# Quantised transformer block with grouped self- and cross-attention and gated feed-forward

A Trainium2 kernel in raw Bass, and a series of changes to it. Each change is traced through the code, then its result is given.

The kernel runs a transformer block over four blocks of 512 tokens: layer norm, quantised inputs, grouped self- and cross-attention, an output projection and a gated feed-forward part. Five instruction streams share named SBUF buffers and PSUM banks: SyncE issues loads, stores and transposing DMAs, TensorE does the matmuls, ScalarE the activations and high parts, VectorE the statistics, residual parts and quantisation, and GpSimd the powers and some subtractions. At the start, weight chunks arrive in the two slots of `w_raw`, are scaled in place, and are split by `weight_hi` on ScalarE and `weight_lo` on VectorE into a high and a low part. Nothing is synchronised automatically: every order between engines, and most orders within one engine, rest on counted semaphores such as `w_step`, `w_scaled`, `w_hi_done`, `ln_z` and `x_loaded`.

## The inputs

The reference program's inputs, by name, type and shape:

~~~text
x: float32 [4, 512, 512]
ctx_2048: float32 [4, 512, 512]
L0_xattn_ln_w: float32 [512]
L0_xattn_ln_b: float32 [512]
L0_xattn_wq: float32 [2048, 512]
L0_xattn_wq_scale: float32 []
L0_xattn_q_in_scale: float32 [512]
L0_xattn_wqx: float32 [2048, 512]
L0_xattn_wqx_scale: float32 []
L0_xattn_qx_in_scale: float32 [512]
L0_xattn_wk: float32 [1024, 512]
L0_xattn_wk_scale: float32 []
L0_xattn_k_in_scale: float32 [512]
L0_xattn_wv: float32 [1024, 512]
L0_xattn_wv_scale: float32 []
L0_xattn_v_in_scale: float32 [512]
L0_xattn_w_kv_x: float32 [2048, 512]
L0_xattn_qln_w: float32 [128]
L0_xattn_qln_b: float32 [128]
L0_xattn_kln_w: float32 [128]
L0_xattn_kln_b: float32 [128]
L0_xattn_qxln_w: float32 [128]
L0_xattn_qxln_b: float32 [128]
L0_xattn_kxln_w: float32 [128]
L0_xattn_kxln_b: float32 [128]
L0_xattn_wproj: float32 [512, 4096]
L0_xattn_proj_w_scale: float32 []
L0_xattn_proj_in_scale: float32 []
L0_xattn_proj_smooth: float32 [4096]
L0_ffn_wq_gate: int32 [1408, 512]
L0_ffn_s_gate: float32 [1408]
L0_ffn_wq_up: int32 [1408, 512]
L0_ffn_s_up: float32 [1408]
L0_ffn_wq_down: int32 [512, 1408]
L0_ffn_s_down: float32 [512]
~~~

## The kernel

This version passes the check below. Parts that the changes do not touch are left out, as marked.

~~~python
import itertools
from contextlib import ExitStack
import numpy as np
import concourse.bass as bass
from concourse import mybir
F32 = mybir.dt.float32
BF16 = mybir.dt.bfloat16
I16 = mybir.dt.int16
I32 = mybir.dt.int32
ALU = mybir.AluOpType
ACT = mybir.ActivationFunctionType
AX_X = mybir.AxisListType.X
P = 128
B, T, DM = 4, 512, 512
NTOK = B * T
G, D = 8, 128
HPG = 2
NH = G * HPG
CH = DM // P
TT = T // P
HID = 1408
HC = HID // P
SETS = 4
GW = 8 * D
WP_HALF = 2 * NH // 2
HEADS = 2 * HPG
UNITS = HEADS * TT
TILES = 2 * TT
EPS = 1e-5
FP8_MAX = 448.0
ZERO_POINT = 128.0
EXPONENT = 0x7F80
MIN_BINADE = 2.0 ** -6
KEEP4 = 24.0
MAX_BINADE = 256.0
PP_BUFS = 4
PT_BUFS = 4
FREE = 1
W_FREE = 2
QUANT_STEPS = 4
WP_CASTS, FFN_CASTS = 4, 5
COLS = {}
# ... lines 43 to 46 left out
NCOLS = sum(n for _, n in COLS.values())
def block_kernel(nc, x, ctx_t, w_group, w_proj, w_ffn, cols, s_down, out):
# ... lines 49 to 52 left out
    heads_dram = nc.dram_tensor("quantised_heads", (B, G, P, HEADS * T), BF16, kind="Internal").ap()
    packed = nc.dram_tensor("packed_weights", (P, (G * HEADS + HC) * DM + CH * 2 * HID), BF16, kind="Internal").ap()
    smooth_dram = nc.dram_tensor("inverse_smooth", (G, HEADS * D), F32, kind="Internal").ap()
    stack = ExitStack()
    with stack:
        def sb(name, shape, dt):
            return stack.enter_context(nc.sbuf_tensor(name, shape, dt))
        def psum(name):
            return stack.enter_context(nc.psum_tensor(name, [P, 512], F32))
        def sem(name):
            return stack.enter_context(nc.semaphore(name))
# ... lines 64 to 71 left out
        ident = sb("ident", [P, P], F32)
        col = sb("col", [P, NCOLS], F32)
        wscale = sb("wscale", [P, CH * 8], F32)
        qscaled = sb("qscaled", [P, 6], F32)
        pscale = sb("pscale", [P, 1], F32)
        centre = sb("centre", [P, 8], F32)
        minus_half = sb("minus_half", [P, TT], F32)
        stats = sb("stats", [P, TT, 6], F32)
        moments = sb("moments", [P, TT, 2], F32)
        spread = sb("spread", [P, TT], F32)
        neg_mean = sb("neg_mean", [P, TT], F32)
        rstd = sb("rstd", [P, TT], F32)
        shift = sb("shift", [P, TT], F32)
        w_sum = sb("w_sum", [P, 8], F32)
        w_mean = sb("w_mean", [P, 8], F32)
        w_shift = sb("w_shift", [P, 2 * 8], F32)
        wcentre = sb("wcentre", [P, CH * 8], F32)
        neg_max = sb("neg_max", [P, 4], F32)
        r_sum = sb("r_sum", [P, 4], F32)
        sq_sum = sb("sq_sum", [P, 2, 4], F32)
        head_rstd = sb("head_rstd", [P, 2, 4], F32)
        class Carve:
            def __init__(self, region):
                self.region, self.at = region, 0
            def __call__(self, shape, dt):
                n = int(np.prod(shape)) * (2 if dt in (F32, I32) else 1)
                v = self.region[:, self.at:self.at + n]
                self.at += n
                if dt != BF16:
                    v = v.bitcast(dt)
                if len(shape) == 1:
                    return v
                names = "abcde"[:len(shape)]
                return v.rearrange(f"p ({' '.join(names)}) -> p {' '.join(names)}",
                                   **{k: s for k, s in zip(names[1:], shape[1:])})
        def c_(name, i=0, n=1):
            at = COLS[name][0] + i
            return col[:, at:at + n]
        RB = (SETS + 2) * CH * T
        PART, PAR = CH * GW, 2 * CH * GW
# ... lines 112 to 117 left out
        W_FIRST = B * RB
        def w_par(par, at, n):
            start = W_FIRST + PAR + at
            return wide[:, bass.ds(start - par * PAR, n)]
        def home(at):
            carve = Carve(wide)
            carve.at = at
            return carve
# ... lines 126 to 138 left out
        def ctx_in(b):
            return ctx_raw[:] if b < 2 else x_in[:, b % 2]
        def wp_rows(r, n):
            half, at = divmod(r, WP_HALF)
            return (wp_high if half else wp_low)[:, at:at + n]
# ... lines 144 to 179 left out
        IN_BANKS = [*ps_o, ps_y]
        ps_up = ps_o
        EARLY_BANKS = [*ps_pj, ps_qt]
        OUT_BANKS = [*EARLY_BANKS, ps_s[1]]
        START_BANKS = [*ps_pj, *ps_s]
        def raw(c):
            return w_raw[:, bass.ds((c % 2) * GW, GW)]
        waited_act = sem("waited_act")
        waited_dve = sem("waited_dve")
        waited_sp = sem("waited_sp")
        smooth_in = sem("smooth_in")
        smooth_inverted = sem("smooth_inverted")
        smooth_out = sem("smooth_out")
        cols_in = sem("cols_in")
        ident_zero = sem("ident_zero")
        ones_set = sem("ones_set")
        const_ready = sem("const_ready")
        scales_ready = sem("scales_ready")
        wcentre_set = sem("wcentre_set")
        first_x = [sem(f"first_x{tt}") for tt in range(TT)]
        x_loaded = [sem(f"x_loaded{i}") for i in range(2)]
        ctx_loaded = sem("ctx_loaded")
        ctx_hi_done = sem("ctx_hi_done")
        ctx_lo_done = sem("ctx_lo_done")
        ln_step = sem("ln_step")
        ln_var = sem("ln_var")
        ln_pow = sem("ln_pow")
        ln_rstd = sem("ln_rstd")
        ln_z = sem("ln_z")
        zt_done = sem("zt_done")
        in_scaled = sem("in_scaled")
        quant_step = sem("quant_step")
        xq_done = sem("xq_done")
        w_loaded = sem("w_loaded")
        w_half = [sem(f"w_half{i}") for i in range(2)]
        w_step = sem("w_step")
        w_scaled = sem("w_scaled")
        first_scaled = sem("first_scaled")
        w_hi_done = sem("w_hi_done")
        w_ready = sem("w_ready")
        proj_done = sem("proj_done")
        sq_done = sem("sq_done")
        vhi_done = sem("vhi_done")
        vlo_done = sem("vlo_done")
        red_done = sem("red_done")
        rstd_done = sem("rstd_done")
        qn_done = sem("qn_done")
# ... lines 227 to 263 left out
        hhi_done = sem("hhi_done")
        hlo_done = sem("hlo_done")
        down_done = sem("down_done")
        scaled_done = sem("scaled_done")
        out_ready = sem("out_ready")
        out_stored = [sem(f"out_stored{i}") for i in range(2)]
        LN_STEPS = 2 * TT
        ACT_FIRST = 2
        CTX_DIRECT = 2
        CTX_SLOTS = (2, 2, 3, 3, 4, 4, 5, 5)
        def ctx_pieces(b):
            return b + 1 if b < CTX_DIRECT else CTX_DIRECT + CH * (b - CTX_DIRECT + 1)
        GU_AT = G * HEADS * DM
        WD_AT = GU_AT + CH * 2 * HID
        WP_PIECES = G * HEADS // 2
        WD_PIECES = -(-HC // 2)
        WP_CUT = GU_AT // WP_CASTS
        FFN_CUT = -(-(CH * 2 * HID + HC * DM) // FFN_CASTS)
        SLOTS = B * UNITS
        GROUP_TILES = B * TILES
        GROUP_HEADS = B * HEADS
        MAX_LAG, EXP_LAG, LO_LAG, TURN_LAG = 1, 1, 1, 3
        PV_LAG, Y_LAG, HEAD_LAG, STORE_LAG = 5, 6, 10, 12
        SQ_LAG, VAR_LAG, QN_LAG = 1, 1, 2
        QT_SLOTS = (10, 12, 14)
        QK_LAG, FULL_LAG, REST_LAG = 0, 1, 3
        QUANT_LAG, QUANT_END_LAG = 6, 9
        SCALE_CUTS = (0, 1, 4, 5, 7)
        FIRST_PREP = {"sums": (2, 10, 22, 31), "scale0": (6, 14, 26, 38), "scale1": (6, 14, 26, 38),
                      "scale2": (7, 15, 27, 39), "scale3": (7, 15, 27, 39), "hi0": (9, 17, 32, 41),
                      "hi1": (9, 17, 32, 41), "lo": (11, 19, 35, 43)}
        PREP = {"sums": 3, "scale0": 6, "scale1": 7, "scale2": 10, "scale3": 11, "hi0": 12, "hi1": 13, "lo": 15}
        PREP_BASE = (-20, -4, 12, 28)
        EARLY_LOADS, HALF_STEP = 2, 2
        LOAD_BASE = (-32, -16, 0, 16)
        FIRST_LOADS = {CH + 2: 16, CH + 3: 24, 2 * CH: 40}
        SMOOTH_SLOT = 36
        UNIT_FREE = PV_LAG
        TAIL = 4 + STORE_LAG
        HEADS_FIRST, HEADS_PIECES = SLOTS - UNITS + 3, 2 * G
        CLIP_FIRST = HEADS_FIRST + 1
        OUT_FIRST = HEADS_FIRST + 2
        NEXT_HEADS, NEXT_CLIP = SLOTS + 3, SLOTS + 7
        SUM_SLOTS = (SLOTS + 6, SLOTS + 6, SLOTS + 8)
        NEXT_CUTS = (0, 22, 26, G * HEADS)
        EARLY_TILES, OUT_PAIR, DRAIN_STEP, THIRD_LAG = 3, HEADS // 2, 16, 4
        TAIL_SLOTS = [0, 1, 3, 4, 6, 7, 9, 10, 12, 13, 15, 16, 18, 19, 21, 22]
        TAIL_SLOTS += [24, 25, 27, 28, 30, 31, 33, 34, 36, 37, 39, 40, 42, 43, 45]
        TAIL_SLOTS += [SLOTS + 6 + n for n in range(WD_PIECES)]
        OFFSET_LAG = 6
        X_FIRST = WP_PIECES + CH * 2 * HID // GW
        X_DONE = X_FIRST + TT
# ... lines 316 to 325 left out
        def slots(last):
            return range(SLOTS + (TAIL if last else 0))
        def unit_at(slot, lag, first):
            u = slot - lag
            return [u] if u < SLOTS and (u >= 0 or not first) else []
        def head_at(slot, lag, first):
            u = slot - lag - (TT - 1)
            return [u // TT] if u % TT == 0 and u < SLOTS and (u >= 0 or not first) else []
        def tile_at(slot, lag, first, last):
            k, odd = divmod(slot - lag - 1, 2)
            n = GROUP_TILES - TILES if last else GROUP_TILES
            return [k] if not odd and k < n and (k >= 0 or not first) else []
        def turn_at(slot, lag, first, last):
            n = GROUP_TILES // TT - (2 if last else 0)
            at = [divmod(slot - lag - first_slot, 2 * TT) for first_slot in QT_SLOTS]
            return [(q, j) for j, (q, rest) in enumerate(at) if rest == 0 and q < n and (q >= 0 or not first)]
        def prep_at(g, slot, step):
            at = SLOTS * g + slot
            found = [CH + c for c in range(CH) if at == FIRST_PREP[step][c]]
            return found + [CH * t + c for t in range(2, G) for c in range(CH)
                            if at == SLOTS * (t - 1) + PREP_BASE[c] + PREP[step]]
        def load_at(n):
            return FIRST_LOADS.get(n, SLOTS * (n // CH - 1) + LOAD_BASE[n % CH])
        def tile_place(k):
            return (k // TILES + 1) % 2, k % TILES
        START_TURN = TT + 1
        def pieces_until(b):
            return CH + 2 * b
        def at_start(t):
            return isinstance(t, int) and t < TILES
        HEAD_OF_TURN = (2, 0, 1)
        GROUP_TURNS = 3 * GROUP_TILES // TT
        def quad_place(q):
            return (q // 2 + 1) % 2, q % 2
        def smooth_rows_of(group_index, head):
            return rsmooth[:, bass.ds((group_index % 2) * (HEADS * D) + head * D, D)]
        def tile_bank(i, t):
            return START_BANKS[i % len(START_BANKS)] if at_start(t) else ps_pj[i % 2]
# ... lines 364 to 376 left out
        def home_free(n):
            if n < WP_PIECES // 2:
                return GROUP_TILES * (G - 1)
            if n < WP_PIECES or X_FIRST <= n < X_DONE:
                return GROUP_TILES * (G - 1) + TILES
            if n < X_FIRST:
                return GROUP_TILES * (G - 1) + 2 * TILES
            return GROUP_TILES * (G - 1) + 3 * TILES
        def tail_waits(n):
            return [(tail_in[0], 16 * ((n + 1) // 2)), (tail_in[1], 16 * (n // 2))]
        block = stack.enter_context(nc.Block())
        @block.sync
        def _(sp):
            for first in (w_loaded, heads_stored, *out_stored):
                sp.sem_inc(first, 16 * FREE)
            sp.dma_start(col[:], cols).then_inc(cols_in, 16)
            def load_x(b):
                if b >= 2:
                    sp.wait_ge(ln_z, b - 1)
                sp.dma_start(x_in[:, b % 2], x_tiles[b]).then_inc(x_loaded[b % 2], 16)
            def load_weights(c):
                sp.wait_ge(w_loaded, 16 * (c + FREE))
                sp.wait_ge(w_ready, c - 1 + W_FREE)
                sp.dma_start(raw(c), wg_chunks[0, c]).then_inc(w_loaded, 16)
            def load_ctx(b):
                if 1 <= b < CTX_DIRECT:
                    sp.wait_ge(ctx_lo_done, b)
                if b >= CTX_DIRECT:
                    sp.wait_ge(ln_z, b + 1)
                    sp.wait_ge(ctx_loaded, 16 * b)
                sp.dma_start(ctx_in(b), ctx_chunks[:, :, b * T:(b + 1) * T]).then_inc(ctx_loaded, 16)
            for tt in range(TT):
                sp.dma_start(x_in[:, 0, tt], x_tiles[0][:, tt]).then_inc(first_x[tt], 16)
            load_weights(0)
            load_x(1)
            load_weights(1)
            load_ctx(0)
            sp.wait_ge(smooth_inverted, 1)
            sp.dma_start(smooth_dram.rearrange("g (q n) -> (g q) n", n=G * HEADS), inv_smooth[:]).then_inc(smooth_out, 16)
            load_x(2)
            load_weights(2)
            sp.wait_ge(smooth_out, 16)
            sp.dma_start(rsmooth[:, 0:HEADS * D], smooth_dram[0].partition_broadcast(P)).then_inc(smooth_in, 16)
            load_x(3)
            load_weights(3)
            for b in range(1, B):
                load_ctx(b)
            def load_half(n, half):
                if n > CH:
                    sp.wait_ge(w_half[half], 16 * (n - CH))
                sp.wait_ge(w_ready, n - 1 + W_FREE)
                at = slice(half * (GW // 2), (half + 1) * (GW // 2))
                sp.dma_start(raw(n)[:, at], wg_chunks[n // CH, n % CH][:, at]).then_inc(w_half[half], 16)
            for n in range(CH, CH + EARLY_LOADS):
# ... lines 431 to 450 left out
            def load_next_heads(half):
                if half == 0:
                    sp.wait_ge(heads_stored, 16 * (GROUP_HEADS * (G - 1) + 2 * HEADS + FREE))
                for i in range(G // 2):
                    q = half * (G // 2) + i
                    sp.dma_start(early_heads[:, q], heads_dram[1, q].rearrange("p (h t) -> p h t", h=HEADS)[:, :, 0:P])\
                        .then_inc(early_in[q], 16)
            def group(g, first, last):
                for slot in slots(last):
                    for u in unit_at(slot, TURN_LAG, first):
                        sp.wait_ge(plo_done, SLOTS * g + u + 1)
                        sp.sem_inc(waited_sp, 1)
                        if not first or u >= PT_BUFS:
                            sp.wait_ge(pv_done, SLOTS * g + u - PT_BUFS + 1)
                            sp.sem_inc(waited_sp, 1)
                        sp.dma_start_transpose(pt[:, u % PT_BUFS], pp[:, u % PP_BUFS].rearrange("p h t -> p (h t)"))\
                            .then_inc(pt_landed[u % PT_BUFS], 16)
# ... lines 468 to 480 left out
                    for H in head_at(slot, HEAD_LAG, first):
                        sp.wait_ge(heads_done, GROUP_HEADS * g + H + 1)
                        sp.sem_inc(waited_sp, 1)
                        if not first or H >= HEADS:
                            sp.wait_ge(heads_stored, 16 * (GROUP_HEADS * g + H - HEADS + 1 + FREE))
                            sp.sem_inc(waited_sp, 1)
                        sp.dma_start_transpose(heads_t[:, H % HEADS].rearrange("p (q s) -> p q s", s=P), heads_n[:, H % 2])\
                            .then_inc(turned[H % 2], 16)
# ... lines 489 to 498 left out
            def store(b, tt):
                sp.wait_ge(out_ready, TT * b + tt + 1)
                dst = out_tiles[b, tt] if isinstance(b, int) else out_tiles[bass.ds(b, 1), tt].rearrange("o p d -> (o p) d")
                sp.dma_start(dst, y_out[:, tt % 2]).then_inc(out_stored[tt % 2], 16)
            sp.wait_ge(heads_stored, 16 * (GROUP_HEADS * G + FREE))
            with sp.Fori(1, B) as b:
# ... lines 505 to 507 left out
                sp.wait_ge(x1_done, TT * b)
                sp.dma_start(x_res[:], x_tiles[bass.ds(b, 1)].rearrange("o p t d -> (o p) t d")).then_inc(x_back, 16)
                for tt in range(TT):
                    store(b - 1, tt)
# ... lines 512 to 516 left out
        def _(pe):
            mm, tr = nc.tensor.matmul, nc.tensor.transpose
            pe.wait_ge(const_ready, 1)
            def turn_in(b, c):
                n = CH * b + c
                if c == 0:
                    pe.wait_ge(ln_z, b + 1)
                if n >= len(IN_BANKS):
                    pe.wait_ge(in_scaled, n + 1 - len(IN_BANKS))
                for tt in range(TT):
                    last = tr(IN_BANKS[n % len(IN_BANKS)][:, tt * P:(tt + 1) * P], z2[:, tt, c * P:(c + 1) * P], ident[:])
                last.then_inc(zt_done, 1)
# ... lines 529 to 531 left out
            def w_at(par, part, c, at, n):
                start = part * PART + c * GW + at
                return w_par(par, start, n)
            def project(b, i, half, par, t):
# ... lines 536 to 538 left out
                if half == 0 and at_start(t):
                    if t >= len(START_BANKS):
                        pe.wait_ge(qn_done, t + 1 - len(START_BANKS))
                elif half == 0:
                    pe.wait_ge(qn_done, t - 1)
# ... lines 544 to 559 left out
            def out_matmul(bank, tt, f):
                last = mm(bank[:], heads_in[:, f // HEADS, f % HEADS, tt * P:(tt + 1) * P], wp_rows(f, 1)[:, 0],
                          start=(f == 0), stop=(f == G * HEADS - 1))
                if f == G * HEADS - 1:
                    last.then_inc(pj_done, 1)
# ... lines 565 to 650 left out
            def out_projection(b, done=0):
                pe.wait_ge(clipped, HEADS_PIECES + b)
                for tt in range(done, TT):
                    if tt >= 2:
                        pe.wait_ge(x1_done, TT * b + tt - 1)
                    for f in range(G * HEADS):
                        out_matmul(ps_s[tt % 2], tt, f)
# ... lines 658 to 710 left out
                gate_up(b)
            feed_forward(1, 1)
            with pe.Fori(2, B) as b:
                feed_forward(b)
            for tt in range(TT):
                down(B - 1, tt, False)
        @block.scalar
        def _(act):
            a = nc.scalar.activation
            def weight_scale(c, scaled=w_scaled):
                act.wait_ge(w_step, 2 * (c + 1))
                for h in range(7):
                    head = raw(c)[:, h * D:(h + 1) * D]
                    at = 8 * (c % 2) + h
                    last = a(head, head, ACT.Identity, scale=wscale[:, 8 * c + h:8 * c + h + 1], bias=w_shift[:, at:at + 1])
                last.then_inc(scaled, 1)
            def weight_hi(par, c, count, half=None):
                act.wait_ge(w_scaled, count)
                act.sem_inc(waited_act, 1)
                at, end = (half * GW // 2, (half + 1) * GW // 2) if half is not None else (0, GW)
                done = a(w_par(par, c * GW + at, end - at), raw(c)[:, at:end], ACT.Copy)
                if half != 0:
                    done.then_inc(w_hi_done, 1)
            act.wait_ge(scales_ready, 1)
            def scale_in(b, c):
                n = CH * b + c
                act.wait_ge(zt_done, n + 1)
                for s in range(SETS):
                    k = s * CH + c
                    last = a(xq[b][:, s, c], IN_BANKS[n % len(IN_BANKS)][:], ACT.Identity,
                             scale=ln_scale[:, k:k + 1], bias=ln_bias[:, k:k + 1])
                last.then_inc(in_scaled, 1)
            def normalise(b):
                act.wait_ge(ln_rstd, b + 1)
                act.wait_ge(zt_done, CH * b)
                for tt in range(TT):
                    last = a(z2[:, tt], x_in[:, b % 2, tt], ACT.Identity, scale=rstd[:, tt:tt + 1], bias=shift[:, tt:tt + 1])
                last.then_inc(ln_z, 1)
            def ctx_part(b):
                act.wait_ge(ctx_loaded, 16 * (b + 1))
                a(ctx_hi[b][:], ctx_in(b), ACT.Copy).then_inc(ctx_hi_done, 1)
            weight_scale(0, first_scaled)
            scale_in(0, 0)
            scale_in(0, 1)
            act.wait_ge(first_scaled, 1)
            weight_hi(0, 0, 1)
            scale_in(0, 2)
            weight_hi(0, 1, 2)
            scale_in(0, 3)
            normalise(1)
            ctx_part(0)
            for c in range(CH):
                scale_in(1, c)
            weight_scale(2)
            weight_hi(0, 2, 3)
            normalise(2)
            scale_in(2, 0)
            weight_scale(3)
            weight_hi(0, 3, 4)
            for c in range(1, CH):
                scale_in(2, c)
            def squares(i, t):
                act.wait_ge(proj_done, t + 1)
                act.wait_ge(red_done, t)
                a(sq[:, :, 0:D], tile_bank(i, t)[:, 0:3 * D].rearrange("p (h d) -> p h d", h=3), ACT.Square).then_inc(sq_done, 1)
            def v_part(b, i, t):
                a(v_hi[:, b % 2, i // TT, i % TT, 0:D], tile_bank(i, t)[:, 3 * D:4 * D], ACT.Copy).then_inc(vhi_done, 1)
            def head_norm(i, t, turns):
                act.wait_ge(vlo_done, t + 1)
                act.wait_ge(rstd_done, t + 1)
                if not isinstance(t, int) or t >= TILES:
                    act.wait_ge(qt_done, turns)
                for h in range(3):
                    hs = slice(h * D, (h + 1) * D)
                    last = a(qn[:, i, hs], tile_bank(i, t)[:, hs], ACT.Copy, scale=head_rstd[:, i % 2, h:h + 1])
                last.then_inc(qn_done, 1)
            def qk_columns(q, j):
                cross = q % 2
                if j == 0:
                    return qscaled[:, 4 + cross:5 + cross], c_("kxln_b") if cross else c_("kln_b")
                return qscaled[:, 2 * cross:2 * cross + 1], qscaled[:, 2 * cross + 1:2 * cross + 2]
            def qk_high(q, j, n):
                act.wait_ge(qt_done, n + 1)
                b, cross = quad_place(q)
                w, bias = qk_columns(q, j)
                a(qk_hi[:, b, cross, HEAD_OF_TURN[j]], ps_qt[:], ACT.Identity, bias=bias, scale=w)
            def qk_whole(q, j, n):
                if not isinstance(n, int) or n >= 2:
                    act.wait_ge(qklo_done, n - 1)
                w, bias = qk_columns(q, j)
                a(qk_full[:, (q + j) % 2], ps_qt[:], ACT.Identity, bias=bias, scale=w).then_inc(full_done, 1)
            def qk_part(q, j, n):
                qk_high(q, j, n)
                qk_whole(q, j, n)
# ... lines 805 to 821 left out
            ctx_part(3)
            act.wait_ge(xq_done, pieces_until(B - 1))
            act.wait_ge(ctx_lo_done, CTX_DIRECT)
            def group(g, first, last):
                for slot in slots(last):
# ... lines 827 to 833 left out
                    for half in range(2):
                        for n in prep_at(g, slot, f"hi{half}"):
                            if n == CH and half == 0:
                                act.wait_ge(ctx_lo_done, ctx_pieces(2))
                            weight_hi(n // CH % 2, n % CH, n + 1, half)
                    for u in unit_at(slot, EXP_LAG, first):
                        act.wait_ge(max_done, SLOTS * g + u + 1)
                        if not first or u >= 2:
                            act.wait_ge(plo_done, SLOTS * g + u - 1)
                        a(p_exp[:, u % 2], ps_s[u % 2][:], ACT.Exp, bias=neg_max[:, u % 4:u % 4 + 1])
                        if not first or u >= PP_BUFS:
                            act.wait_ge(pt_landed[u % PT_BUFS], 16 * SLOTS // PT_BUFS * g + 16 * (u // PT_BUFS))
                        a(pp[:, u % PP_BUFS, 0], ps_s[u % 2][:], ACT.Exp, bias=neg_max[:, u % 4:u % 4 + 1])\
                            .then_inc(exp_done, 1)
# ... lines 848 to 853 left out
            def finish(b):
                for tt in range(TT):
                    act.wait_ge(z3t_done, TT * b + tt + 1)
                    a(zt_hi[:, :, tt * P:(tt + 1) * P], ps_zt[tt % 2].rearrange("p (c t) -> p c t", c=CH), ACT.Copy)\
                        .then_inc(zthi_done, 1)
                def h_part(m):
                    act.wait_ge(hid_done, HC * b + m + 1)
                    a(h_hi[:, m], hid[:, m % 2], ACT.Copy).then_inc(hhi_done, 1)
                for m in range(HC):
                    act.wait_ge(gate_done, HC * b + m + 1)
                    if m >= 2:
                        act.wait_ge(hid_done, HC * b + m - 1)
                    a(silu[:, m % 2], ps_pj[m % 2][:], ACT.Silu, scale=c_("s_gate", m)).then_inc(silu_done, 1)
                    if m >= 1:
# ... lines 868 to 872 left out
        def _(pool):
            nc.gpsimd.memset(ident[:], 0.0).then_inc(ident_zero, 1)
            pool.wait_ge(ident_zero, 1)
            nc.gpsimd.affine_select(out=ident[:], in_=ident[:], compare_op=ALU.not_equal, fill=1.0, base=0,
                                    pattern=[[-1, P]], channel_multiplier=1).then_inc(const_ready, 1)
            nc.gpsimd.memset(minus_half[:], -0.5).then_inc(const_ready, 1)
            tt_ = nc.gpsimd.tensor_tensor
            def power(n):
                pool.wait_ge(ln_var, n + 1)
                return tt_(rstd[:], spread[:], minus_half[:, 0:TT], ALU.pow)
            def cast(n):
# ... lines 884 to 890 left out
                nc.gpsimd.dma_start(dst, src).then_inc(cast_out[n], 16)
            pool.wait_ge(const_ready, 2)
            power(0).then_inc(ln_rstd, 1)
            for b in range(1, B):
# ... lines 895 to 902 left out
            def head_power(i, t):
                pool.wait_ge(red_done, t + 1)
                tt_(head_rstd[:, i % 2, 0:3], sq_sum[:, i % 2, 0:3], minus_half[:, 0:3], ALU.pow).then_inc(rstd_done, 1)
            def qk_rest(q, j, n):
                pool.wait_ge(full_done, n + 1)
                b, cross = quad_place(q)
                h = HEAD_OF_TURN[j]
                tt_(qk_lo[:, b, cross, h], qk_full[:, (q + j) % 2], qk_hi[:, b, cross, h], ALU.subtract)\
                    .then_inc(qklo_done, 1)
# ... lines 912 to 929 left out
            with pool.Fori(0, B) as b:
                power(B + b).then_inc(ln_rstd, 1)
                for m in range(HC):
                    pool.wait_ge(hhi_done, HC * b + m + 1)
                    tt_(h_lo[:, m], hid[:, m % 2], h_hi[:, m], ALU.subtract).then_inc(hlo_done, 1)
        @block.vector
        def _(dve):
            v = nc.vector
            dve.sem_inc(w_ready, W_FREE)
            dve.sem_inc(w_scaled, 1)
            dve.sem_inc(y_done, UNIT_FREE)
            v.memset(v_hi[:, :, :, :, D:D + 2].rearrange("p a b c n -> p (a b c) n"), 1.0)
            v.memset(centre[:], 1.0 / D).then_inc(ones_set, 1)
            dve.wait_ge(ones_set, 1)
            dve.wait_ge(cols_in, 16)
            v.reciprocal(rscale, c_("in_scale", 0, SETS * CH)).then_inc(ones_set, 1)
            v.reciprocal(inv_smooth[:], c_("smooth", 0, G * HEADS)).then_inc(smooth_inverted, 1)
            v.tensor_tensor(pscale[:], c_("proj_in"), c_("proj_w"), ALU.mult)
            for k, (name, factor) in enumerate((("qln_w", 1.0), ("qln_b", D ** -0.5), ("qxln_w", 1.0), ("qxln_b", D ** -0.5),
# ... lines 949 to 955 left out
            dve.wait_ge(ones_set, 3)
            for s in range(SETS):
                sets = slice(s * CH, (s + 1) * CH)
                v.tensor_tensor(ln_scale[:, sets], c_("ln_w", 0, CH), rscale[:, sets], ALU.mult)
                v.tensor_tensor(ln_bias[:, sets], c_("ln_b", 0, CH), rscale[:, sets], ALU.mult)
            for k, s in ((0, 0), (1, 0), (2, 2), (3, 3), (4, 1), (5, 1)):
                last = v.tensor_scalar(wscale[:].rearrange("p (c k) -> p c k", k=8)[:, :, k], c_("in_scale", s * CH, CH),
                                       c_("w_scale", s), None, ALU.mult)
            last.then_inc(scales_ready, 1)
            dve.wait_ge(scales_ready, 1)
            for c in (0, *range(ACT_FIRST, CH)):
                v.scalar_tensor_tensor(wcentre[:, 8 * c:8 * c + 8], wscale[:, 8 * c:8 * c + 8], -1.0, centre[:],
                                       ALU.mult, ALU.mult).then_inc(wcentre_set, 1)
            def weight_sums(c, count):
                if count <= CH:
                    dve.wait_ge(w_loaded, 16 * (count + FREE))
                else:
                    for loaded in w_half:
                        dve.wait_ge(loaded, 16 * (count - CH))
                v.tensor_reduce(w_sum[:].rearrange("p (s k) -> p s k", s=2)[:, :, 0:3],
                                raw(c).rearrange("p (s k d) -> p s k d", s=2, k=4)[:, :, 0:3], AX_X, ALU.add).then_inc(w_step, 1)
                dve.wait_ge(w_step, 2 * count - 1)
                v.tensor_tensor(w_mean[:], w_sum[:], centre[:], ALU.mult).then_inc(w_step, 1)
            def weight_scale(c, piece, count):
                if piece == 0:
                    dve.wait_ge(w_step, 2 * count)
                for k in range(SCALE_CUTS[piece], SCALE_CUTS[piece + 1]):
                    head = raw(c)[:, k * D:(k + 1) * D]
                    last = v.tensor_scalar(head, head, w_mean[:, k:k + 1], wscale[:, 8 * c + k:8 * c + k + 1],
                                           ALU.subtract, ALU.mult)
                if piece == len(SCALE_CUTS) - 2:
                    last.then_inc(w_scaled, 1)
            def weight_lo(par, c, count):
                dve.wait_ge(w_hi_done, count)
                hi = w_par(par, c * GW, GW)
                lo = w_par(par, c * GW + PART, GW)
                v.tensor_tensor(lo, raw(c), hi, ALU.subtract).then_inc(w_ready, 1)
            def ln_stats(src):
                for tt in range(TT):
                    v.bn_stats(stats[:, tt], src(tt)).then_inc(ln_step, 1)
            def ln_moments(n):
                dve.wait_ge(ln_step, LN_STEPS * n + TT)
                dve.sem_inc(waited_dve, 1)
                for tt in range(TT):
                    v.bn_aggr(moments[:, tt], stats[:, tt]).then_inc(ln_step, 1)
                dve.wait_ge(ln_step, LN_STEPS * (n + 1))
            def ln_variance(n):
                v.tensor_scalar(spread[:], moments[:, :, 1], EPS, None, ALU.add).then_inc(ln_var, 1)
            def ln_twice_variance(n):
                if n >= 1:
                    dve.wait_ge(ln_rstd, n)
                v.tensor_scalar(neg_mean[:], moments[:, :, 0], -1.0, None, ALU.mult)
                v.tensor_scalar(spread[:], moments[:, :, 1], 1.0 + EPS, EPS * EPS, ALU.mult, ALU.add).then_inc(ln_var, 1)
            def ln_apply(n, src, dst):
                dve.wait_ge(ln_rstd, n + 1)
                for tt in range(TT):
                    last = v.tensor_scalar(dst[:, tt], src(tt), moments[:, tt, 0:1], rstd[:, tt:tt + 1],
                                           ALU.subtract, ALU.mult)
                last.then_inc(ln_z, 1)
            def layer_norm(n, src, dst):
                ln_stats(src)
                ln_moments(n)
                ln_variance(n)
                ln_apply(n, src, dst)
            def quantise(n, b, c, wide_by, between=None):
                val = xq[b][:, :, c:c + wide_by]
                magnitude = mag[:, 0:SETS * wide_by * T].rearrange("p (s c t) -> p s c t", s=SETS, c=wide_by)
                dve.wait_ge(in_scaled, CH * b + c + wide_by)
                v.tensor_scalar(val, val, FP8_MAX, -FP8_MAX, ALU.min, ALU.max).then_inc(quant_step, 1)
                dve.wait_ge(quant_step, QUANT_STEPS * n + 1)
                v.tensor_scalar(magnitude.bitcast(I16), val.bitcast(I16), EXPONENT, None, ALU.bitwise_and)\
                    .then_inc(quant_step, 1)
                dve.wait_ge(quant_step, QUANT_STEPS * n + 2)
                v.tensor_scalar(magnitude, magnitude, MIN_BINADE, KEEP4, ALU.max, ALU.mult).then_inc(quant_step, 1)
                if between is not None:
                    evacuate(between)
                dve.wait_ge(quant_step, QUANT_STEPS * n + 3)
                v.tensor_tensor(val, val, magnitude, ALU.add).then_inc(quant_step, 1)
                dve.wait_ge(quant_step, QUANT_STEPS * (n + 1))
                v.tensor_tensor(val, val, magnitude, ALU.subtract).then_inc(xq_done, 1)
            def x_at(b):
                return lambda tt: x_in[:, b % 2, tt]
            def start_norm(b):
                if b == 0:
                    for tt in range(TT):
                        dve.wait_ge(first_x[tt], 16)
                        v.bn_stats(stats[:, tt], x_at(0)(tt)).then_inc(ln_step, 1)
                else:
                    dve.wait_ge(x_loaded[b % 2], 16 * ((b + 1) // 2))
                    ln_stats(x_at(b))
                ln_moments(b)
                ln_twice_variance(b)
            def ctx_rest(b):
                dve.wait_ge(ctx_hi_done, b + 1)
                v.tensor_tensor(ctx_lo[b][:], ctx_in(b), ctx_hi[b][:], ALU.subtract).then_inc(ctx_lo_done, 1)
            def ctx_piece(b, c):
                dve.wait_ge(ctx_hi_done, b + 1)
                v.tensor_tensor(ctx_lo[b][:, c], ctx_in(b)[:, c], ctx_hi[b][:, c], ALU.subtract).then_inc(ctx_lo_done, 1)
            def head_squares(i, t):
                dve.wait_ge(sq_done, t + 1)
                v.tensor_reduce(sq_sum[:, i % 2, 0:3], sq[:, :, 0:D + 1], AX_X, ALU.add)\
                    .then_inc(red_done, 1)
            def v_rest(b, i, t):
                dve.wait_ge(vhi_done, t + 1)
                v.tensor_tensor(v_lo[:, b % 2, i // TT, i % TT], tile_bank(i, t)[:, 3 * D:4 * D],
                                v_hi[:, b % 2, i // TT, i % TT, 0:D], ALU.subtract).then_inc(vlo_done, 1)
            def evacuate(i):
                head_squares(i, i)
                v_rest(0, i, i)
            def weight_shifts(c):
                dve.wait_ge(w_loaded, 16 * (c + 1 + FREE))
                dve.wait_ge(w_step, 2 * c)
                v.tensor_reduce(w_sum[:].rearrange("p (s k) -> p s k", s=2)[:, :, 0:3],
                                raw(c).rearrange("p (s k d) -> p s k d", s=2, k=4)[:, :, 0:3], AX_X, ALU.add).then_inc(w_step, 1)
                dve.wait_ge(w_step, 2 * c + 1)
                dve.wait_ge(wcentre_set, CH - ACT_FIRST + 1)
                v.tensor_tensor(w_shift[:, 8 * (c % 2):8 * (c % 2) + 8], w_sum[:], wcentre[:, 8 * c:8 * c + 8], ALU.mult)\
                    .then_inc(w_step, 1)
            def weights_centred(c):
                weight_sums(c, c + 1)
                for piece in range(len(SCALE_CUTS) - 1):
                    weight_scale(c, piece, c + 1)
            start_norm(0)
            weight_shifts(0)
            ln_apply(0, x_at(0), z2)
            dve.wait_ge(w_step, 2)
            weights_centred(1)
            quantise(0, 0, 0, 1)
            start_norm(1)
            weight_lo(0, 0, 1)
            quantise(1, 0, 1, 1)
            weight_lo(0, 1, 2)
            quantise(2, 0, 2, 1)
            weight_shifts(2)
            start_norm(2)
            quantise(3, 0, 3, 1)
            weight_shifts(3)
            ctx_rest(0)
            weight_lo(0, 2, 3)
# ... lines 1095 to 1107 left out
            def clip(view):
                v.tensor_scalar(view, view, FP8_MAX, -FP8_MAX, ALU.min, ALU.max).then_inc(clipped, 1)
            def clip_piece(p):
                dve.wait_ge(heads_piece[p % 2], 16 * (p // 2 + 1))
                h = p % 2 * OUT_PAIR
                clip(heads_in[:, p // 2, h:h + OUT_PAIR].rearrange("p h t -> p (h t)"))
            def take_offset(n):
                for landed, count in tail_waits(n + 1):
                    dve.wait_ge(landed, count)
                view = tail_piece(n)[1]
                v.tensor_scalar(view, view, -ZERO_POINT, None, ALU.add).then_inc(offset_done, 1)
            def clip_heads(b):
                dve.wait_ge(heads_back, 16 * b)
                clip(heads_in.rearrange("p g h t -> p (g h t)"))
            def x1_at(b, tt):
                if isinstance(b, int):
                    at = (b % 2) * TT * DM + tt * DM
                    return x1[:, at:at + DM]
                return x1[:, bass.ds((b % 2) * (TT * DM) + tt * DM, DM)]
            def first_sum(tt):
# ... lines 1128 to 1133 left out
                dve.wait_ge(x1_done, tt + 1)
                v.bn_stats(stats[:, tt], x1_at(0, tt)).then_inc(ln_step, 1)
            def first_norm():
                ln_moments(B)
                ln_variance(B)
                dve.wait_ge(ln_rstd, B + 1)
                for tt in range(TT):
                    v.tensor_scalar(z3[:, tt], x1_at(0, tt), moments[:, tt, 0:1], rstd[:, tt:tt + 1],
                                    ALU.subtract, ALU.mult).then_inc(first_z, 1)
            def group(g, first, last):
                for slot in slots(last):
# ... lines 1145 to 1151 left out
                    for u in unit_at(slot, Y_LAG, first):
                        H, qt = u // TT, u % TT
                        dve.wait_ge(rsum_done, SLOTS * g + u + 1)
                        if u % SLOTS == 0:
                            dve.wait_ge(smooth_in, 16 * (g + u // SLOTS + 1))
                        dve.sem_inc(waited_dve, 1)
                        v.scalar_tensor_tensor(y[:, H % 2, qt * D:(qt + 1) * D], ps_o[u % 2][:, 0:D],
                                               r_sum[:, u % 4:u % 4 + 1],
# ... lines 1160 to 1203 left out
            def residual(b, banks):
# ... lines 1205 to 1209 left out
                dve.wait_ge(x1_done, TT * (b + 1))
                dve.sem_inc(waited_dve, 1)
                layer_norm(B + b, lambda tt: x1_at(b, tt), z3)
            def output(b, tt):
                dve.wait_ge(down_done, TT * b + tt + 1)
                v.tensor_tensor(scaled[:, tt % 2], ps_s[tt % 2][:], sdown[:], ALU.mult).then_inc(scaled_done, 1)
                dve.wait_ge(scaled_done, TT * b + tt + 1)
                dve.wait_ge(out_stored[tt % 2], 16 * (TT // 2 * b + tt // 2 + FREE))
                v.tensor_tensor(y_out[:, tt % 2], scaled[:, tt % 2], x1_at(b, tt), ALU.add).then_inc(out_ready, 1)
            def z_rest(b, tt):
                dve.wait_ge(zthi_done, TT * b + tt + 1)
                dst = slice(tt * P, (tt + 1) * P)
                v.tensor_tensor(zt_lo[:, :, dst], ps_zt[tt % 2].rearrange("p (c t) -> p c t", c=CH), zt_hi[:, :, dst],
                                ALU.subtract).then_inc(ztlo_done, 1)
# ... lines 1224 to 1259 left out
def kernel(**inputs):
# ... lines 1261 to 1265 left out
    def per_group(w, n):
        return w.reshape(G, n, DM).transpose(0, 2, 1)
# ... lines 1268 to 1273 left out
    def column(v):
        return np.broadcast_to(v.reshape(1, 1), (P, 1))
    def by_partition(w):
        return w.reshape(-1, P, w.shape[1]).transpose(1, 0, 2)
    def chunked(v):
        return v.reshape(-1, P).T
# ... lines 1280 to 1299 left out
    args = [nc.dram_tensor(n, v.shape, mybir.dt.from_np(v.dtype), kind="ExternalInput").ap() for n, v in arrays.items()]
    out = nc.dram_tensor("out", (NTOK, DM), F32, kind="ExternalOutput").ap()
# ... lines 1302 to 1305 left out
~~~

## The check

Each version is built for the chip and then run in the instruction-level simulator with its race detector on. The run must end, and the outputs must be finite and agree with the reference within bounds. A version can fail by a data race (a PSUM bank conflict among them), a semaphore race, a deadlock, NaN or inf, wrong values, a read of memory that it has not written, or a refusal by the build. The simulator fills memory that was never written with NaN and refuses most reads of bytes that still belong to an earlier tile.

## Change 1, to the kernel above

~~~diff
--- before.py
+++ after.py
@@ -214,7 +214,6 @@
         w_half = [sem(f"w_half{i}") for i in range(2)]
         w_step = sem("w_step")
         w_scaled = sem("w_scaled")
-        first_scaled = sem("first_scaled")
         w_hi_done = sem("w_hi_done")
         w_ready = sem("w_ready")
         proj_done = sem("proj_done")
@@ -717,13 +716,13 @@
         @block.scalar
         def _(act):
             a = nc.scalar.activation
-            def weight_scale(c, scaled=w_scaled):
+            def weight_scale(c):
                 act.wait_ge(w_step, 2 * (c + 1))
                 for h in range(7):
                     head = raw(c)[:, h * D:(h + 1) * D]
                     at = 8 * (c % 2) + h
                     last = a(head, head, ACT.Identity, scale=wscale[:, 8 * c + h:8 * c + h + 1], bias=w_shift[:, at:at + 1])
-                last.then_inc(scaled, 1)
+                last.then_inc(w_scaled, 1)
             def weight_hi(par, c, count, half=None):
                 act.wait_ge(w_scaled, count)
                 act.sem_inc(waited_act, 1)
@@ -749,10 +748,9 @@
             def ctx_part(b):
                 act.wait_ge(ctx_loaded, 16 * (b + 1))
                 a(ctx_hi[b][:], ctx_in(b), ACT.Copy).then_inc(ctx_hi_done, 1)
-            weight_scale(0, first_scaled)
+            weight_scale(0)
             scale_in(0, 0)
             scale_in(0, 1)
-            act.wait_ge(first_scaled, 1)
             weight_hi(0, 0, 1)
             scale_in(0, 2)
             weight_hi(0, 1, 2)
@@ -936,7 +934,6 @@
         def _(dve):
             v = nc.vector
             dve.sem_inc(w_ready, W_FREE)
-            dve.sem_inc(w_scaled, 1)
             dve.sem_inc(y_done, UNIT_FREE)
             v.memset(v_hi[:, :, :, :, D:D + 2].rearrange("p a b c n -> p (a b c) n"), 1.0)
             v.memset(centre[:], 1.0 / D).then_inc(ones_set, 1)
@@ -1078,7 +1075,6 @@
             start_norm(0)
             weight_shifts(0)
             ln_apply(0, x_at(0), z2)
-            dve.wait_ge(w_step, 2)
             weights_centred(1)
             quantise(0, 0, 0, 1)
             start_norm(1)
~~~

This change drops `first_scaled` and VectorE's initial `w_scaled` increment, so ScalarE's scaling of chunk 0 raises `w_scaled` itself, and it removes the `w_step` wait before `weights_centred(1)`. Two things are to be checked: whether `w_scaled` at 1 proves to `weight_hi(0, 0, 1)` that chunk 0 is scaled, and whether `weight_shifts(0)` has finished with `w_sum` before `weight_sums(1, 2)` rewrites it.

ScalarE's `weight_scale(0)` ends with `last.then_inc(w_scaled, 1)`. VectorE's `weights_centred(1)` raises the same semaphore once, and on its way waits for `w_loaded` at 48 and for `w_step` at 3 and 4, which VectorE alone has raised. ScalarE is not in that chain, so the first count can be chunk 1's, and `act.wait_ge(w_scaled, count)` with `count` 1 does not prove `raw(0)` scaled.

That fault comes second, because VectorE raises `w_scaled` only behind its own `weight_sums(1, 2)`. There the `tensor_reduce` rewrites `w_sum`, which the multiply of `weight_shifts(0)` reads. The multiply's completion is `w_step` at 2. Before the reduction VectorE awaits `w_step` at 1, `ln_rstd` at 1, which follows from `start_norm(0)`, and `w_loaded` at 48. All three can be reached while the multiply is unfinished, so the write of `w_sum` races with the read.

On a chip the in-order queue and the four `tensor_scalar` calls of `ln_apply` would keep the two apart; the check demands a semaphore.

Verdict: it fails with a data race.

Result: the version failed with a data race.

~~~text
RaceCondition: Single-core race (core 0)
WRITE(w_sum) without proper synchronization with prior op READ(w_sum) which is DVE instruction #45, but this WRITE is only synchronized with DVE instructions through #44.
Prior Instruction I-30481 : DVE TensorTensor wait:S[wcentre_set]>=3 out=[dt.float32@w_shift_set:[[16, 128], [1, 8]]] in=[dt.float32@w_sum_set:[[8, 128], [1, 8]], dt.float32@wcentre_set:[[32, 128], [1, 8]]] op=AluOpType.mult  update:S[w_step]++1
Current Instruction I-30488 : DVE TensorReduce wait:S[w_loaded]>=48 out=[dt.float32@w_sum_set:[[8, 128], [4, 2], [1, 3]]] in=[dt.float32@w_raw_set+1024:[[2048, 128], [512, 2], [128, 3], [1, 128]]] op=AluOpType.add axis=AxisListType.X  update:S[w_step]++1
~~~

## Change 2, to the kernel above

~~~diff
--- before.py
+++ after.py
@@ -90,6 +90,7 @@
         r_sum = sb("r_sum", [P, 4], F32)
         sq_sum = sb("sq_sum", [P, 2, 4], F32)
         head_rstd = sb("head_rstd", [P, 2, 4], F32)
+        warm = sb("warm", [P, 1], F32)
         class Carve:
             def __init__(self, region):
                 self.region, self.at = region, 0
@@ -214,7 +215,6 @@
         w_half = [sem(f"w_half{i}") for i in range(2)]
         w_step = sem("w_step")
         w_scaled = sem("w_scaled")
-        first_scaled = sem("first_scaled")
         w_hi_done = sem("w_hi_done")
         w_ready = sem("w_ready")
         proj_done = sem("proj_done")
@@ -717,13 +717,13 @@
         @block.scalar
         def _(act):
             a = nc.scalar.activation
-            def weight_scale(c, scaled=w_scaled):
+            def weight_scale(c):
                 act.wait_ge(w_step, 2 * (c + 1))
                 for h in range(7):
                     head = raw(c)[:, h * D:(h + 1) * D]
                     at = 8 * (c % 2) + h
                     last = a(head, head, ACT.Identity, scale=wscale[:, 8 * c + h:8 * c + h + 1], bias=w_shift[:, at:at + 1])
-                last.then_inc(scaled, 1)
+                last.then_inc(w_scaled, 1)
             def weight_hi(par, c, count, half=None):
                 act.wait_ge(w_scaled, count)
                 act.sem_inc(waited_act, 1)
@@ -749,10 +749,8 @@
             def ctx_part(b):
                 act.wait_ge(ctx_loaded, 16 * (b + 1))
                 a(ctx_hi[b][:], ctx_in(b), ACT.Copy).then_inc(ctx_hi_done, 1)
-            weight_scale(0, first_scaled)
             scale_in(0, 0)
             scale_in(0, 1)
-            act.wait_ge(first_scaled, 1)
             weight_hi(0, 0, 1)
             scale_in(0, 2)
             weight_hi(0, 1, 2)
@@ -936,7 +934,6 @@
         def _(dve):
             v = nc.vector
             dve.sem_inc(w_ready, W_FREE)
-            dve.sem_inc(w_scaled, 1)
             dve.sem_inc(y_done, UNIT_FREE)
             v.memset(v_hi[:, :, :, :, D:D + 2].rearrange("p a b c n -> p (a b c) n"), 1.0)
             v.memset(centre[:], 1.0 / D).then_inc(ones_set, 1)
@@ -963,7 +960,7 @@
                                        c_("w_scale", s), None, ALU.mult)
             last.then_inc(scales_ready, 1)
             dve.wait_ge(scales_ready, 1)
-            for c in (0, *range(ACT_FIRST, CH)):
+            for c in range(ACT_FIRST, CH):
                 v.scalar_tensor_tensor(wcentre[:, 8 * c:8 * c + 8], wscale[:, 8 * c:8 * c + 8], -1.0, centre[:],
                                        ALU.mult, ALU.mult).then_inc(wcentre_set, 1)
             def weight_sums(c, count):
@@ -1068,7 +1065,7 @@
                 v.tensor_reduce(w_sum[:].rearrange("p (s k) -> p s k", s=2)[:, :, 0:3],
                                 raw(c).rearrange("p (s k d) -> p s k d", s=2, k=4)[:, :, 0:3], AX_X, ALU.add).then_inc(w_step, 1)
                 dve.wait_ge(w_step, 2 * c + 1)
-                dve.wait_ge(wcentre_set, CH - ACT_FIRST + 1)
+                dve.wait_ge(wcentre_set, CH - ACT_FIRST)
                 v.tensor_tensor(w_shift[:, 8 * (c % 2):8 * (c % 2) + 8], w_sum[:], wcentre[:, 8 * c:8 * c + 8], ALU.mult)\
                     .then_inc(w_step, 1)
             def weights_centred(c):
@@ -1076,9 +1073,10 @@
                 for piece in range(len(SCALE_CUTS) - 1):
                     weight_scale(c, piece, c + 1)
             start_norm(0)
-            weight_shifts(0)
+            weight_sums(0, 1)
             ln_apply(0, x_at(0), z2)
-            dve.wait_ge(w_step, 2)
+            for piece in range(len(SCALE_CUTS) - 1):
+                weight_scale(0, piece, 1)
             weights_centred(1)
             quantise(0, 0, 0, 1)
             start_norm(1)
~~~

This change moves the centring and scaling of weight chunk 0 from ScalarE to VectorE, drops `first_scaled` and chunk 0's `wcentre` entry, and allocates `warm`. Two things are to be checked: whether each `w_scaled` count awaited by `weight_hi` proves that its own chunk is scaled, and whether `w_mean` still holds chunk 0's means until the `weight_scale(0, piece, 1)` calls have read them.

`w_scaled` now starts at 0. VectorE adds the first count in `weight_scale(0, 3, 1)`, where `piece == len(SCALE_CUTS) - 2`, and the second at the end of `weights_centred(1)`. ScalarE's `weight_scale(2)` stands behind `weight_hi(0, 1, 2)`, which waits for 2, so it adds the third. VectorE's chunk 4 cannot come earlier: its load waits for `w_ready` at 5, hence for `weight_lo(0, 2, 3)`. Later totals are kept, since one starting increment gives way to one for chunk 0.

`weight_sums(0, 1)` writes `w_mean` and brings `w_step` to 2, which piece 0 awaits; the four pieces read columns 0 to 6. The next writer of `w_mean` waits for `w_step` at 3. That count comes from chunk 1's reduction, queued behind all seven `tensor_scalar` calls, and the Trainium skill's page "PSUM — Partial Sum Buffer" calls VectorE's queue strict FIFO. The wait for 2 also covers the read of `w_sum`.

`wcentre_set` receives 2 increments and `weight_shifts` awaits 2. Nothing uses `warm`.

Verdict: it passes the check.

Result: the version passed the check.

## Change 3, on top of change 2

~~~diff
--- before.py
+++ after.py
@@ -197,7 +197,6 @@
         const_ready = sem("const_ready")
         scales_ready = sem("scales_ready")
         wcentre_set = sem("wcentre_set")
-        first_x = [sem(f"first_x{tt}") for tt in range(TT)]
         x_loaded = [sem(f"x_loaded{i}") for i in range(2)]
         ctx_loaded = sem("ctx_loaded")
         ctx_hi_done = sem("ctx_hi_done")
@@ -405,8 +404,7 @@
                     sp.wait_ge(ln_z, b + 1)
                     sp.wait_ge(ctx_loaded, 16 * b)
                 sp.dma_start(ctx_in(b), ctx_chunks[:, :, b * T:(b + 1) * T]).then_inc(ctx_loaded, 16)
-            for tt in range(TT):
-                sp.dma_start(x_in[:, 0, tt], x_tiles[0][:, tt]).then_inc(first_x[tt], 16)
+            load_x(0)
             load_weights(0)
             load_x(1)
             load_weights(1)
@@ -1033,13 +1031,8 @@
             def x_at(b):
                 return lambda tt: x_in[:, b % 2, tt]
             def start_norm(b):
-                if b == 0:
-                    for tt in range(TT):
-                        dve.wait_ge(first_x[tt], 16)
-                        v.bn_stats(stats[:, tt], x_at(0)(tt)).then_inc(ln_step, 1)
-                else:
-                    dve.wait_ge(x_loaded[b % 2], 16 * ((b + 1) // 2))
-                    ln_stats(x_at(b))
+                dve.wait_ge(x_loaded[b % 2], 16 * (b // 2 + 1))
+                ln_stats(x_at(b))
                 ln_moments(b)
                 ln_twice_variance(b)
             def ctx_rest(b):
~~~

This change replaces the four per-tile loads of block 0 and their `first_x` semaphores with one `load_x(0)` counted on `x_loaded[0]`. Two things are to be checked: whether the threshold `16 * (b // 2 + 1)` in `start_norm` matches the loads counted on `x_loaded[b % 2]` for every block, and whether `load_x(2)` starts only after block 0's load was awaited and `x_in[:, 0]` was read.

`load_x(b)` adds 16 to `x_loaded[b % 2]`. Blocks 0 and 2 therefore bring `x_loaded[0]` to 16 and 32, and blocks 1 and 3 bring `x_loaded[1]` to 16 and 32. The threshold `16 * (b // 2 + 1)` gives 16, 16, 32 and 32 for blocks 0 to 3. Each is the full count of that block's own load and of the earlier one on the same semaphore.

`load_x(2)` waits for `ln_z` at 1. That increment is on the last `tensor_scalar` of `ln_apply(0, x_at(0), z2)`, which VectorE issues after `start_norm(0)` has awaited `x_loaded[0]` at 16. The four `bn_stats` reads are finished by then, because `ln_moments(0)` waits for `ln_step` at 4, and the four `ln_apply` reads end with the instruction that raises `ln_z`. So `x_in[:, 0]` is free, and the two loads are never in flight together on `x_loaded[0]`.

On the other semaphore, `load_x(3)` waits for `ln_z` at 2, raised by `normalise(1)`, which needs `ln_rstd` at 2 and so follows `start_norm(1)`. No partial count can satisfy a wait.

Verdict: it passes the check.

Result: the version passed the check.

## Change 4, to the kernel above

~~~diff
--- before.py
+++ after.py
@@ -1078,7 +1078,6 @@
             start_norm(0)
             weight_shifts(0)
             ln_apply(0, x_at(0), z2)
-            dve.wait_ge(w_step, 2)
             weights_centred(1)
             quantise(0, 0, 0, 1)
             start_norm(1)
~~~

This change removes VectorE's wait for `w_step` to reach 2 between `ln_apply(0, x_at(0), z2)` and `weights_centred(1)`. Two things are to be checked: whether the multiply in `weight_shifts(0)` is ordered before the reduction in `weight_sums(1, 2)` that rewrites `w_sum`, and whether `w_step` at 3 proves that this reduction has finished before `w_mean` is computed.

The multiply in `weight_shifts(0)` reads `w_sum[:]` and raises `w_step` to 2 when it completes. Behind it on VectorE's queue come `ln_apply`, which waits for `ln_rstd` at 1, and `weight_sums(1, 2)`, which waits for `w_loaded` at 48 and then reduces into `w_sum`. GpSimd's `power(0)` raises `ln_rstd` from `ln_var`, set in `start_norm(0)` before the multiply. `load_weights(1)` needs `w_loaded` at 32 and `w_ready` at 2, the starting value. Neither wait implies the multiply; the newest VectorE work awaited is `w_step` at 1, the first reduction.

The second place holds. The three increments up to `w_step` 3 are the first reduction, the multiply and the second reduction, one each, so 3 needs all of them before `w_mean` is computed. But that wait stands after the reduction has written.

The write of `w_sum` thus has no semaphore against the multiply's read: a data race. On a chip the four `tensor_scalar` calls between them would separate the two; it is the check's rule that is broken.

Verdict: it fails with a data race.

Result: the version failed with a data race.

~~~text
RaceCondition: Single-core race (core 0)
WRITE(w_sum) without proper synchronization with prior op READ(w_sum) which is DVE instruction #45, but this WRITE is only synchronized with DVE instructions through #44.
Prior Instruction I-30483 : DVE TensorTensor wait:S[wcentre_set]>=3 out=[dt.float32@w_shift_set:[[16, 128], [1, 8]]] in=[dt.float32@w_sum_set:[[8, 128], [1, 8]], dt.float32@wcentre_set:[[32, 128], [1, 8]]] op=AluOpType.mult  update:S[w_step]++1
Current Instruction I-30490 : DVE TensorReduce wait:S[w_loaded]>=48 out=[dt.float32@w_sum_set:[[8, 128], [4, 2], [1, 3]]] in=[dt.float32@w_raw_set+1024:[[2048, 128], [512, 2], [128, 3], [1, 128]]] op=AluOpType.add axis=AxisListType.X  update:S[w_step]++1
~~~
